# A change to a kernel

A Trainium2 kernel in raw Bass. Each change is traced through the code before it is run; then its result is given, and at the end why.

## The inputs

From the reference program:

~~~python
kernel_name = 'mk_xattn_ffn_d1_seqx_r8_7290b5'
~~~

The reference program's inputs, by name, type and shape:

~~~text
x: float32 [64, 64, 128]
ctx_1024: float32 [64, 64, 128]
L0_xattn_ln_g: float32 [128]
L0_xattn_ln_b: float32 [128]
L0_xattn_cln_g: float32 [128]
L0_xattn_cln_b: float32 [128]
L0_xattn_Wq: float32 [128, 1024]
L0_xattn_Wkv: float32 [128, 128]
L0_xattn_Wo: float32 [1024, 128]
L0_xattn_Wff1: float32 [128, 1024]
L0_xattn_Wff2: float32 [512, 128]
L0_ffn_ln1_g: float32 [128]
L0_ffn_ln1_b: float32 [128]
L0_ffn_ln2_g: float32 [128]
L0_ffn_ln2_b: float32 [128]
L0_ffn_wq: float32 [128, 128]
L0_ffn_bq: float32 [128]
L0_ffn_wk: float32 [128, 128]
L0_ffn_bk: float32 [128]
L0_ffn_wv: float32 [128, 128]
L0_ffn_bv: float32 [128]
L0_ffn_wo: float32 [128, 128]
L0_ffn_bo: float32 [128]
L0_ffn_gate_w: float32 [128, 8]
L0_ffn_gate_b: float32 [8]
L0_ffn_w1: float32 [8, 128, 512]
L0_ffn_b1: float32 [8, 512]
L0_ffn_w2: float32 [8, 512, 128]
L0_ffn_b2: float32 [8, 128]
~~~

## The kernel

This version passes the check below. Parts that the changes do not touch are left out, as marked.

~~~python
from contextlib import ExitStack
import concourse.bass as bass
from concourse import mybir
from concourse.alu_op_type import AluOpType as ALU
F32 = mybir.dt.float32
I32 = mybir.dt.int32
ACT = mybir.ActivationFunctionType
AX_X = mybir.AxisListType.X
P = 128
SEQ = 64
PER_TILE = P // SEQ
TILES = 4
GT = TILES * P
GB = GT // SEQ
HEADS = 16
HP = HEADS // 2
D1 = 64
D2 = P // HEADS
FF = 512
FC = FF // P
EXPERTS = 8
BLOCK = 128
BA = BLOCK // P
WIDE = 128
EPS = 1e-5
SCALE1 = float(D1) ** -0.5
SCALE2 = float(D2) ** -0.5
LN_G, LN_B, CLN_G, CLN_B, LN1_G, LN1_B, LN2_G, LN2_B, BQ, BK = range(10)
EW1, EW2, EB1, EB2, EN = 0, FF, FF + FC * P, FF + FC * P + FC, FF + FC * P + FC + P
RN, RT, RI, ROW = 0, P, 2 * P, 2 * P + 1
SLOTS = 6
def psum_uses(attn1, attn2, prepare, route):
    uses = []
# ... lines 34 to 39 left out
    if attn1:
        uses += [f"Q{h}" for h in range(1, HP)]
    for p in range(TILES):
        if attn1 and p:
            uses += [f"o1a{p - 1}", f"o1b{p - 1}"]
        if attn2 and p == 0:
            uses += ["H", "k2", "q2", "v2a", "v2b"]
        if attn1:
            uses += [f"fh{p}", f"fg{p}"]
        if attn2 and p:
            uses += [f"o2{p - 1}"]
    if attn1:
# ... lines 52 to 64 left out
    placed, bank = [], 0
    for name in uses:
        placed.append((name, bank))
        if not (attn1 and name in (f"o2{TILES - 1}", "O", "P")):
            bank = 1 - bank
    return placed
MIDDLE_VECTOR_STEPS = 41
class Step:
    def __init__(self, g, attn1, attn2, prepare, route, before):
        self.g, self.attn1, self.attn2, self.prepare, self.route = g, attn1, attn2, prepare, route
        self.uses = psum_uses(attn1, attn2, prepare, route)
        self.used = [before(0), before(1)]
    def bank(self, name):
        return dict(self.uses)[name]
    def full(self, name):
        bank = self.bank(name)
        return self.used[bank] + [n for n, b in self.uses if b == bank].index(name) + 1
    def item1(self, p):
        return TILES * self.g + p
    def item2(self, p):
        return TILES * (self.g - 1) + p
def wait(engine, semaphore, value):
    if isinstance(value, int) and value <= 0:
        return
    engine.wait_ge(semaphore, value)
def build(nc, x, ctx_in, wq1, wk1, wv1, wo1, wff1, wff2, wq2, wk2, wv2, wo2, vectors, bv, bo, gate_w,
# ... lines 91 to 97 left out
    sorted_in = nc.dram_tensor("sorted_in", [idle_at + BLOCK, ROW], F32, kind="Internal").ap()
    es = ExitStack()
    with es:
        def sb(name, shape, dt=F32):
            return es.enter_context(nc.sbuf_tensor(name, shape, dt))
        def ps(name, shape):
            return es.enter_context(nc.psum_tensor(name, shape, F32))
        def sem(name):
            return es.enter_context(nc.semaphore(name))
# ... lines 107 to 147 left out
        prob2 = sb("prob2", [P, HEADS, SEQ])
        pT1 = sb("pT1", [P, HP, P])
        pT2 = sb("pT2", [P, HP, P])
# ... lines 151 to 154 left out
        hnT = sb("hnT", [P, GT])
        q2T = sb("q2T", [P, GT])
        k2T = sb("k2T", [P, GT])
        v2block = sb("v2block", [P, GB, HP + WIDE // (PER_TILE * 2 * D2) - 1, 2, D2])
        kspread = sb("kspread", [P, 2, PER_TILE, HEADS, SEQ])
        o2 = sb("o2", [P, TILES, P])
        o2T = q2T
        h2T = hnT
        max1 = sb("max1", [P, HEADS])
        max2 = sb("max2", [P, HEADS])
        sum1 = sb("sum1", [P, HEADS])
        sum2 = sb("sum2", [P, HEADS])
        inv1 = sb("inv1", [P, HEADS])
        inv2 = sb("inv2", [P, HEADS])
        rows_out = sb("rows_out", [P, TILES, ROW])
        logits = sb("logits", [P, TILES, EXPERTS])
        chosen_wide = sb("chosen_wide", [P, WIDE])
# ... lines 172 to 196 left out
        def from_buffer(buffer, at, shape):
            names = "abcd"[:len(buffer.shape) - 1]
            flat = buffer[:].rearrange(f"p {' '.join(names)} -> p ({' '.join(names)})")
            if len(shape) == 1:
                return flat[:, at:at + shape[0]]
            return flat[:, at:at + shape[0] * shape[1]].rearrange("p (a b) -> p a b", a=shape[0])
# ... lines 203 to 210 left out
        shared = [ps(f"shared{i}", [P, GT]) for i in range(2)]
# ... lines 212 to 225 left out
        dve_done = sem("dve_done")
        bank_full = [sem(f"bank_full{i}") for i in range(2)]
        bank_free = [sem(f"bank_free{i}") for i in range(2)]
# ... lines 229 to 233 left out
        score2_full = sem("score2_full")
        score2_free = sem("score2_free")
        exp2_done = sem("exp2_done")
        inv2_ready = sem("inv2_ready")
        prob2_ready = sem("prob2_ready")
        tr_full = sem("tr_full")
        tr_free = sem("tr_free")
        tanh_done = sem("tanh_done")
# ... lines 242 to 245 left out
        positions_ready = sem("positions_ready")
# ... lines 247 to 260 left out
        FIRST = dict(attn1=True, attn2=False, prepare=True, route=False)
        SECOND = dict(attn1=True, attn2=True, prepare=True, route=False)
        MID = dict(attn1=True, attn2=True, prepare=True, route=True)
        LAST = dict(attn1=True, attn2=True, prepare=False, route=True)
        DRAIN = dict(attn1=False, attn2=True, prepare=False, route=True)
        ROUTE = dict(attn1=False, attn2=False, prepare=False, route=True)
        def in_bank(kind, b):
            return sum(bank == b for _, bank in psum_uses(**kind))
        def first_step():
            return Step(0, before=lambda b: 1, **FIRST)
        def second_step():
            return Step(1, before=lambda b: 1 + in_bank(FIRST, b), **SECOND)
        def at_middle(g, b):
            return 1 + in_bank(FIRST, b) + in_bank(SECOND, b) + (g - 2) * in_bank(MID, b)
        def middle_step(g):
            return Step(g, before=lambda b: at_middle(g, b), **MID)
        def last_step():
            return Step(groups - 1, before=lambda b: at_middle(groups - 1, b), **LAST)
        def drain_step():
            return Step(groups, before=lambda b: at_middle(groups - 1, b) + in_bank(LAST, b), **DRAIN)
        def route_step():
            return Step(groups + 1, before=lambda b: at_middle(groups - 1, b) + in_bank(LAST, b)
                        + in_bank(DRAIN, b), **ROUTE)
        def wait_read(engine, s, name):
            engine.wait_ge(bank_free[s.bank(name)], s.full(name))
        def group_rows(rows, g):
            return rows[:, bass.ds(g * TILES, TILES), :] if not isinstance(g, int) else \
                rows[:, g * TILES:(g + 1) * TILES, :]
        def run_pipeline(engine, body):
            body(first_step())
            body(second_step())
            with engine.Fori(2, groups - 1) as g:
                body(middle_step(g))
            body(last_step())
            body(drain_step())
            body(route_step())
        def transposes_before(s):
            if isinstance(s.g, int) and s.g == 0:
                return 0
            return TILES + (s.g - 1) * 2 * TILES
# ... lines 301 to 311 left out
        def tr_index(s, which, p):
            return transposes_before(s) + tr_order[(s.attn1, s.attn2)].index((which, p))
        def mid_bank(slot, c):
            at = c // 2 * GT + c % 2 * BLOCK
            return (score1, score2)[slot][:].rearrange("p h j -> p (h j)")[:, at:at + BLOCK]
        def turned_bank(slot):
            return transposed[:].rearrange("p h c -> p (h c)")[:, slot % 2 * GT:slot % 2 * GT + BLOCK]
        def y_bank(slot):
            return shared[slot % 2][:, 0:BLOCK]
        block = es.enter_context(nc.Block())
        WEIGHTS_IN = 16 * 16
        def for_blocks(engine, run):
            for s in range(SLOTS):
                run(s, s, 1)
            with engine.Fori(1, blocks // SLOTS) as i:
                for slot in range(SLOTS):
                    run(SLOTS * i + slot, slot, i + 1)
            for s in range(blocks // SLOTS * SLOTS, blocks):
                run(s, s % SLOTS, s // SLOTS + 1)
        def put_filling(engine, some):
            engine.wait_ge(filling_at_ready, 1)
            for e in some:
                at = engine.value_load(filling_at[0:1, e:e + 1], min_val=0, max_val=idle_at - BLOCK)
                engine.dma_start(sorted_in[bass.ds(at, BLOCK), :].rearrange("(p a) d -> p a d", p=P),
                                 filling[:]).then_inc(filled, 16)
# ... lines 337 to 364 left out
            def load_block(s, slot, nth):
                wait(sp, y_ready, s - SLOTS + 1)
                at = sp.value_load(block_at_i[0:1, bass.ds(s, 1)], min_val=0, max_val=idle_at)
                sp.dma_start(block_rows[slot], sorted_in[bass.ds(at, BLOCK), :].rearrange(
                    "(p a) d -> p a d", p=P)).then_inc(block_in[slot], 16)
# ... lines 370 to 377 left out
        def _(pool):
            steps = [0]
            def step(ins):
                steps[0] += 1
                ins.then_inc(const_step, 1)
                pool.wait_ge(const_step, steps[0])
            nc.gpsimd.memset(ident[:], 0.0)
            nc.gpsimd.memset(head_mask[:], 1.0)
# ... lines 386 to 391 left out
            nc.gpsimd.memset(chosen_wide[:], 0.0)
            nc.gpsimd.memset(gw_s[:], 0.0)
            step(nc.gpsimd.memset(below[:], 1.0))
            step(nc.gpsimd.affine_select(out=ident[:], in_=ident[:], compare_op=ALU.not_equal, fill=1.0,
                                         base=0, pattern=[[-1, P]], channel_multiplier=1))
            step(nc.gpsimd.affine_select(out=head_mask[:], in_=head_mask[:], compare_op=ALU.is_ge, fill=0.0,
                                         base=0, pattern=[[-D2, HEADS]], channel_multiplier=1))
# ... lines 399 to 413 left out
            def spread(s, p):
                for b in range(PER_TILE):
                    at = (PER_TILE * p + b) * SEQ
                    ins = nc.gpsimd.tensor_tensor(
                        kspread[:, p % 2, b], k2T[:, None, at:at + SEQ].to_broadcast([P, HEADS, SEQ]),
                        head_mask[:, :, None].to_broadcast([P, HEADS, SEQ]), ALU.mult)
                ins.then_inc(spread_ready, 1)
            def normalise(prob, inv, inv_ready, count, ready):
                pool.wait_ge(inv_ready, count + 1)
                nc.gpsimd.tensor_tensor(prob[:], prob[:], inv[:, :, None].to_broadcast([P, HEADS, SEQ]),
                                        ALU.mult).then_inc(ready, 1)
            def inverse_root(which, n, ready, count, done):
                pool.wait_ge(ready, count)
                nc.gpsimd.tensor_tensor(rstd[which][:, 0:n], var[which][:, 0:n], minus_half[:, 0:n],
                                        ALU.pow).then_inc(done, 1)
            for turn, n in ((1, 2 * TILES), (2, TILES)):
                inverse_root("next", n, next_var_ready, turn, next_rstd_ready)
            def scatter(s):
                for t in range(TILES):
                    nc.gpsimd.indirect_dma_start(
                        out=sorted_in, out_offset=bass.IndirectOffsetOnAxis(ap=position_i[:, t:t + 1], axis=0),
                        in_=rows_out[:, t, :], in_offset=None).then_inc(scattered, 16)
            def body(s):
                if not (s.attn1 or s.attn2):
                    pool.wait_ge(positions_ready, groups)
                    scatter(s)
                    return
                if s.attn2:
                    for turn in (1, 2):
                        inverse_root("rows", TILES, var_ready, 3 * (s.g - 1) + turn, rstd_ready)
                    wait_read(pool, s, "k2")
                    spread(s, 0)
                for p in range(TILES):
                    if s.attn2 and p:
                        normalise(prob2, inv2, inv2_ready, s.item2(p - 1), prob2_ready)
                    if s.prepare and p in (1, 3):
                        inverse_root("next", 2 * TILES if p == 1 else TILES, next_var_ready,
                                     2 * (s.g + 1) + (p + 1) // 2, next_rstd_ready)
                    if s.attn1:
                        normalise(prob1, inv1, inv1_ready, s.item1(p), prob1_ready)
                    if s.attn2 and p + 1 < TILES:
                        if p:
                            pool.wait_ge(score2_full, s.item2(p - 1) + 1)
                        spread(s, p + 1)
                if s.attn2:
                    if s.route:
                        pool.wait_ge(positions_ready, s.g - 1)
                    normalise(prob2, inv2, inv2_ready, s.item2(TILES - 1), prob2_ready)
                    if s.route:
                        scatter(s)
                    inverse_root("rows", TILES, var_ready, 3 * s.g, rstd_ready)
            run_pipeline(pool, body)
            def block_out(s, slot, nth):
                pool.wait_ge(block_in[slot], 16 * nth)
                pool.wait_ge(expert_w_ready, s + 1)
                wait(pool, y_ready, s)
                rest = block_rows[slot][:, :, RT:RT + P]
                nc.gpsimd.tensor_tensor(rest, rest, expert_w[slot][:, None, EB2:EB2 + P].to_broadcast([P, BA, P]),
                                        ALU.add).then_inc(rest_ready, 1)
                if not (isinstance(s, int) and s == 0):
                    store(s - 1, (slot - 1) % SLOTS)
            def store(s, slot):
                for a in range(BA):
                    nc.gpsimd.indirect_dma_start(
                        out=out, out_offset=bass.IndirectOffsetOnAxis(ap=token_i[:, slot, a:a + 1], axis=0),
                        in_=y_rows[slot][:, a, :], in_offset=None, bounds_check=tokens - 1,
                        oob_is_err=False).then_inc(out_stored[slot], 16)
            for_blocks(pool, block_out)
            pool.wait_ge(y_ready, blocks)
            store(blocks - 1, (blocks - 1) % SLOTS)
        @block.scalar
        def _(act):
            def take(s, name):
                act.wait_ge(bank_full[s.bank(name)], s.full(name))
                return shared[s.bank(name)]
            def affine(to, bank, gain, bias):
                return nc.scalar.activation(to[:], bank[:], ACT.Identity, bias=vec[:, bias:bias + 1],
                                            scale=vec[:, gain:gain + 1])
            def free(s, name, ins):
                ins.then_inc(bank_free[s.bank(name)], 1)
            def copy_out(which, to, s, p):
                act.wait_ge(tr_full, tr_index(s, which, p) + 1)
                nc.scalar.copy(to[:, 0:HP // 2, :], transposed[:, 0:HP // 2, :])
                nc.scalar.copy(to[:, HP // 2:, :], transposed[:, HP // 2:, :]).then_inc(tr_free, 1)
            def out1(s, p):
                for b in range(PER_TILE):
                    bank = take(s, f"o1{'ab'[b]}{p}")
                    at = p * P + b * SEQ
                    free(s, f"o1{'ab'[b]}{p}",
                         nc.scalar.copy(oT[:, :, at:at + SEQ], bank[:].rearrange("p (h i) -> p h i", h=HP)))
            def out2(s, p):
                bank = take(s, f"o2{p}")[:, 0:PER_TILE * P].rearrange("p (h b c) -> p h b c", h=HP, b=PER_TILE)
                to = o2[:, p, :].rearrange("p (h c) -> p h c", h=HP)
                nc.scalar.copy(to[0:SEQ], bank[0:SEQ, :, 0, :])
                free(s, f"o2{p}", nc.scalar.copy(to[SEQ:P], bank[SEQ:P, :, 1, :]))
            def normed(src, dst, at):
                for t in range(TILES):
                    last = nc.scalar.activation(dst[:, t, :], src[:, t, :], ACT.Identity,
                                                bias=shift_n["next"][:, at + t:at + t + 1],
                                                scale=rstd["next"][:, at + t:at + t + 1])
                return last
            def next_once(g):
                act.wait_ge(next_shift_ready, 2 * g + 1)
                normed(group_rows(x_s, g), xh, 0).then_inc(x_once, 1)
            def next_context(g):
                normed(group_rows(c_s, g), ch, TILES).then_inc(next_rows, 1)
            def next_twice(g):
                act.wait_ge(next_shift_ready, 2 * g + 2)
                normed(xh, xh, 0).then_inc(next_rows, 1)
            next_once(0)
            next_context(0)
            next_twice(0)
            act.wait_ge(weights_in, WEIGHTS_IN)
            act.wait_ge(const_ready, 1)
            for b, (to, gain, bias) in enumerate(((xnT, LN_G, LN_B), (cnT, CLN_G, CLN_B))):
                act.wait_ge(bank_full[b], 1)
                affine(to, shared[b], gain, bias).then_inc(bank_free[b], 1)
            act.wait_ge(rows_in, 32)
            def tanh(s, p):
                bank = take(s, f"fg{p}")
                nc.scalar.activation(tanh_g[:], bank[:], ACT.Tanh, scale=0.5).then_inc(tanh_done, 1)
            def route_in(s):
                bank = take(s, "R")[:, 0:2 * WIDE].rearrange("p (w n) -> p w n", w=2)
                free(s, "R", nc.scalar.copy(rank_count[:].rearrange("p w t e -> p w (t e)"),
                                            bank[:, :, 0:TILES * EXPERTS]))
            def body(s):
# ... lines 540 to 555 left out
                        free(s, f"Q{h}", nc.scalar.copy(qT[:, h, :], take(s, f"Q{h}")[:]))
                for p in range(TILES):
                    if s.attn1 and p:
                        out1(s, p - 1)
                    if s.attn1 and p:
                        tanh(s, p)
                    if s.attn2 and p == 0:
                        free(s, "H", affine(hnT, take(s, "H"), LN1_G, LN1_B))
                    if s.attn1:
                        act.wait_ge(score1_free, s.item1(p) + 1)
                        nc.scalar.activation(prob1[:], prob1[:], ACT.Exp, scale=SCALE1).then_inc(exp1_done, 1)
                    if s.attn2 and p == 0:
# ... lines 568 to 572 left out
                        copy_out("1", pT1, s, p)
                    if s.attn2 and p:
                        copy_out("2", pT2, s, p - 1)
                    if s.attn2:
                        act.wait_ge(score2_free, s.item2(p) + 1)
                        nc.scalar.activation(prob2[:], prob2[:], ACT.Exp, scale=SCALE2).then_inc(exp2_done, 1)
                    if s.attn2 and p:
                        out2(s, p - 1)
                    if s.attn1 and p:
                        copy_out("1", pT1, s, p)
                    if s.prepare and p == 1:
                        next_once(s.g + 1)
                    if s.prepare and p == 2:
                        next_context(s.g + 1)
                    if s.prepare and p == 3:
                        next_twice(s.g + 1)
                if s.attn1:
                    out1(s, TILES - 1)
                if s.attn2:
                    copy_out("2", pT2, s, TILES - 1)
                if s.attn2:
                    out2(s, TILES - 1)
                    free(s, "O", nc.scalar.copy(o2T[:], take(s, "O")[:]))
                if s.attn1:
                    free(s, "W", nc.scalar.copy(yT[:], take(s, "W")[:]))
# ... lines 598 to 605 left out
            def expert_weights(s, slot):
                wait(act, y_ready, s - SLOTS + 1)
                e = act.value_load(block_expert_i[0:1, bass.ds(s, 1)], min_val=0, max_val=EXPERTS - 1)
                nc.scalar.copy(expert_w[slot], expert_all[:, bass.ds(e, 1), :].rearrange("p e n -> p (e n)")).then_inc(
                    expert_w_ready, 1)
            def turned_in(s, slot):
                act.wait_ge(block_turned, s + 1)
                nc.scalar.activation(blockT[slot % 2], turned_bank(slot), ACT.Identity,
                                     bias=vec[:, LN2_B:LN2_B + 1], scale=vec[:, LN2_G:LN2_G + 1]).then_inc(block_T, 1)
            def block_ahead(s, slot, nth):
                if not (isinstance(s, int) and s >= blocks - 1):
                    turned_in(s + 1, (slot + 1) % SLOTS)
                if not (isinstance(s, int) and s >= blocks - 2):
                    expert_weights(s + 2, (slot + 2) % SLOTS)
            act.wait_ge(blocks_ready, 1)
            act.wait_ge(experts_in, 32)
            expert_weights(0, 0)
# ... lines 623 to 626 left out
        def _(dve):
            count = {"base": 0, "n": 0}
            def step(ins):
                count["n"] += 1
                ins.then_inc(dve_done, 1)
                dve.wait_ge(dve_done, count["base"] + count["n"])
            def statistics(which, tiles_of_rows, ready, count):
                for t, rows in enumerate(tiles_of_rows):
                    last = nc.vector.bn_stats(stat[which][:, t, :], rows)
                step(last)
                nc.vector.memset(carrier[:], 0.0)
                for t in range(len(tiles_of_rows)):
                    last = nc.vector.bn_aggr(mv[which][:, t, :], stat[which][:, t, :])
                step(last)
                n = len(tiles_of_rows)
                nc.vector.tensor_scalar(var[which][:, 0:n], mv[which][:, 0:n, 1], EPS, None, ALU.add).then_inc(ready, 1)
                dve.wait_ge(ready, count)
            def tiles_in(rows):
                return [rows[:, t, :] for t in range(TILES)]
            def norm(src, dst, count):
                statistics("rows", tiles_in(src), var_ready, count)
                dve.wait_ge(rstd_ready, count)
                for t in range(TILES):
                    last = nc.vector.tensor_scalar(dst[:, t, :], src[:, t, :], mv["rows"][:, t, 0:1],
                                                   rstd["rows"][:, t:t + 1], ALU.subtract, ALU.mult)
                return last
            def next_shift(n, count):
                dve.wait_ge(next_rstd_ready, count)
                nc.vector.scalar_tensor_tensor(out=shift_n["next"][:, 0:n], in0=mv["next"][:, 0:n, 0], scalar=-1.0,
                                               in1=rstd["next"][:, 0:n], op0=ALU.mult,
                                               op1=ALU.mult).then_inc(next_shift_ready, 1)
                dve.wait_ge(next_shift_ready, count)
            def next_first(g):
                statistics("next", tiles_in(group_rows(x_s, g)) + tiles_in(group_rows(c_s, g)), next_var_ready,
                           2 * g + 1)
            def next_second(g):
                dve.wait_ge(x_once, g + 1)
                dve.wait_ge(next_rows, 2 * g + 1)
                statistics("next", tiles_in(xh), next_var_ready, 2 * g + 2)
            def less_max(score, mx, prob, free_sem):
                step(nc.vector.reduce_max(mx[:], score[:], AX_X))
                nc.vector.tensor_tensor(prob[:], score[:], mx[:, :, None].to_broadcast([P, HEADS, SEQ]),
                                        ALU.subtract).then_inc(free_sem, 1)
            def invert_sum(prob, sm, inv, ready):
                step(nc.vector.reduce_sum(sm[:], prob[:], AX_X))
                nc.vector.reciprocal(inv[:], sm[:]).then_inc(ready, 1)
            dve.wait_ge(rows0_in, 32)
            next_first(0)
# ... lines 675 to 677 left out
            dve.wait_ge(weights_in, WEIGHTS_IN)
            nc.vector.tensor_scalar(wff2_s[:], wff2_s[:], 0.5, None, ALU.mult).then_inc(half_w, 1)
            dve.wait_ge(rows_in, 32)
            dve.wait_ge(const_ready, 1)
            def values2_in(s):
                for half, name in enumerate(("v2a", "v2b")):
                    dve.wait_ge(bank_full[s.bank(name)], s.full(name))
                    bank = shared[s.bank(name)][:].rearrange("p (b h c d) -> p b h c d", b=GB // 2, h=HP, c=2)
                    bias = bv_s[:].rearrange("p (h c d) -> p h c d", h=HP, c=2)
                    to = v2block[:, half * GB // 2:(half + 1) * GB // 2, 0:HP]
                    for c in range(2):
                        rows = slice(c * SEQ, (c + 1) * SEQ)
                        for b in range(GB // 2):
                            last = nc.vector.tensor_tensor(to[rows, b, :, c, :], bank[rows, b, :, c, :],
                                                           bias[rows, :, c, :], ALU.add)
                    last.then_inc(bank_free[s.bank(name)], 1)
            def gated(s, p):
                dve.wait_ge(tanh_done, s.item1(p) + 1)
                fg, fh = s.bank(f"fg{p}"), s.bank(f"fh{p}")
                ins = nc.vector.scalar_tensor_tensor(out=tanh_g[:], in0=tanh_g[:], scalar=1.0,
                                                     in1=shared[fg][:], op0=ALU.add, op1=ALU.mult)
                ins.then_inc(bank_free[fg], 1)
                wait_read(dve, s, f"fg{p}")
                ins = nc.vector.tensor_tensor(ffT[:, p, :], tanh_g[:], shared[fh][:], ALU.mult)
                ins.then_inc(bank_free[fh], 1)
            def choose():
                over = lmax[:, :, None].to_broadcast([P, TILES, EXPERTS])
                step(nc.vector.reduce_max(lmax[:], logits[:], AX_X))
                step(nc.vector.tensor_tensor(chosen, logits[:], over, ALU.is_equal))
                step(nc.vector.tensor_tensor(chosen, chosen, first_wins[:, None, :].to_broadcast([P, TILES, EXPERTS]),
                                             ALU.mult))
                step(nc.vector.reduce_max(lmax[:], chosen, AX_X))
                nc.vector.tensor_tensor(chosen, chosen, over, ALU.is_equal).then_inc(chosen_ready, 1)
            def positions(s):
                wait_read(dve, s, "R")
                dve.wait_ge(chosen_ready, s.g - 1)
                for t in range(TILES):
                    step(nc.vector.tensor_tensor(next_at[:, t + 1], next_at[:, t], rank_count[:, 1, t], ALU.add))
                step(nc.vector.tensor_tensor(spots[:], next_at[:, 0:TILES], rank_count[:, 0], ALU.add))
                step(nc.vector.tensor_tensor(spots[:], spots[:], chosen, ALU.mult))
                step(nc.vector.reduce_sum(position[:], spots[:], AX_X))
                nc.vector.tensor_copy(position_i[:], position[:]).then_inc(positions_ready, 1)
                step(nc.vector.tensor_copy(next_at[:, 0], next_at[:, TILES]))
            def body(s):
# ... lines 722 to 724 left out
                if s.attn2:
                    g = s.g - 1
                    dve.wait_ge(bank_full[s.bank("Y")], s.full("Y"))
                    ins = nc.vector.tensor_tensor(x1[:], group_rows(x_s, g),
                                                  shared[s.bank("Y")][:].rearrange("p (t d) -> p t d", t=TILES),
                                                  ALU.add)
                    ins.then_inc(bank_free[s.bank("Y")], 1)
                    wait_read(dve, s, "Y")
                    step(norm(x1, z, 3 * g + 1))
# ... lines 734 to 736 left out
                for p in range(TILES):
# ... lines 738 to 753 left out
                    if s.attn2:
                        dve.wait_ge(score2_full, s.item2(p) + 1)
                        less_max(score2, max2, prob2, score2_free)
                        dve.wait_ge(exp2_done, s.item2(p) + 1)
                        invert_sum(prob2, sum2, inv2, inv2_ready)
                    if s.prepare and p == 0:
                        next_first(s.g + 1)
                    if s.prepare and p == 1:
                        next_shift(2 * TILES, 2 * s.g + 3)
                    if s.prepare and p == 2:
                        next_second(s.g + 1)
                if s.attn2:
                    g = s.g - 1
                    dve.wait_ge(bank_full[s.bank("P")], s.full("P"))
                    ins = nc.vector.tensor_tensor(z[:], z[:], shared[s.bank("P")][:].rearrange(
                        "p (t d) -> p t d", t=TILES), ALU.add)
                    ins.then_inc(bank_free[s.bank("P")], 1)
                    wait_read(dve, s, "P")
                    wait(dve, scattered, 16 * TILES * (s.g - 1))
# ... lines 773 to 775 left out
                    nc.vector.tensor_tensor(rows_out[:, :, RT:RT + P], x1[:], z[:], ALU.add)
                    dve.wait_ge(bank_full[s.bank("L")], s.full("L"))
                    nc.vector.tensor_tensor(
                        logits[:], shared[s.bank("L")][:, 0:TILES * EXPERTS].rearrange("p (t e) -> p t e", t=TILES),
                        gb_s[:, None, :].to_broadcast([P, TILES, EXPERTS]), ALU.add).then_inc(
                            bank_free[s.bank("L")], 1)
                    wait_read(dve, s, "L")
# ... lines 783 to 826 left out
            def output(s, slot):
                dve.wait_ge(rest_ready, s + 1)
                dve.wait_ge(y_full, s + 1)
                nc.vector.tensor_tensor(y_rows[slot], y_bank(slot).rearrange("p (a d) -> p a d", a=BA),
                                        block_rows[slot][:, :, RT:RT + P], ALU.add).then_inc(y_ready, 1)
# ... lines 832 to 834 left out
        def _(pe):
            def claim(s, name):
                b = s.bank(name)
                wait(pe, bank_free[b], s.full(name) - 1)
                return shared[b]
            def done(s, name, ins):
                ins.then_inc(bank_full[s.bank(name)], 1)
            def turn(bank, rows):
                for t in range(TILES):
                    last = nc.tensor.transpose(bank[:, t * P:(t + 1) * P], rows[:, t, :], ident[:])
                return last
            def mm(to, lhsT, rhs, start=True, stop=True):
                return nc.tensor.matmul(to, lhsT, rhs, start=start, stop=stop)
            def rows_twice(to, T, b, w):
                for half in range(2):
                    last = mm(to[half * SEQ:(half + 1) * SEQ], T[:, b * SEQ:(b + 1) * SEQ], w)
                return last
            def scores1(s, p):
                wait(pe, score1_free, s.item1(p))
                for h in range(HP):
                    if p == 0 and h >= HP - 2:
                        wait_read(pe, s, f"Q{h}")
                    for b in range(PER_TILE):
                        at = p * P + b * SEQ
                        last = mm(score1[b * SEQ:(b + 1) * SEQ, 2 * h:2 * h + 2, :], qT[:, h, at:at + SEQ],
                                  kblock[:, PER_TILE * p + b])
                last.then_inc(score1_full, 1)
            def scores2(s, p):
                wait(pe, score2_free, s.item2(p))
                pe.wait_ge(spread_ready, s.item2(p) + 1)
                for half in range(2):
                    for b in range(PER_TILE):
                        at = p * P + b * SEQ
                        hs = slice(half * HEADS // 2, (half + 1) * HEADS // 2)
                        last = mm(score2[b * SEQ:(b + 1) * SEQ, hs, :], q2T[:, at:at + SEQ],
                                  kspread[:, p % 2, b, hs, :])
                last.then_inc(score2_full, 1)
            def turn_probs(which, s, p):
                prob, ready, item = (prob1, prob1_ready, s.item1(p)) if which == "1" else \
                    (prob2, prob2_ready, s.item2(p))
                pe.wait_ge(ready, item + 1)
                wait(pe, tr_free, tr_index(s, which, p))
                for h in range(HP):
                    last = nc.tensor.transpose(transposed[:, h, :], prob[:, 2 * h:2 * h + 2, :], ident[:])
                last.then_inc(tr_full, 1)
            def values1(s, p):
                pe.wait_ge(tr_free, tr_index(s, "1", p) + 1)
                for b in range(PER_TILE):
                    name = f"o1{'ab'[b]}{p}"
                    bank = claim(s, name)
                    done(s, name, mm(bank[:], vblock[:, PER_TILE * p + b], pT1[:, :, b * SEQ:(b + 1) * SEQ]))
            def values2(s, p):
                pe.wait_ge(tr_free, tr_index(s, "2", p) + 1)
                bank = claim(s, f"o2{p}")
                own = PER_TILE * 2 * D2
                for h in range(HP):
                    last = mm(bank[:, h * own:h * own + WIDE], pT2[:, h, :],
                              v2block[:, PER_TILE * p:PER_TILE * (p + 1), h:h + WIDE // own].rearrange(
                                  "p b h c d -> p h b (c d)"))
                done(s, f"o2{p}", last)
            pe.wait_ge(const_ready, 1)
            pe.wait_ge(next_rows, 2)
            for b, rows in enumerate((xh, ch)):
                turn(shared[b], rows).then_inc(bank_full[b], 1)
            pe.wait_ge(weights_in, WEIGHTS_IN)
            pe.wait_ge(half_w, 1)
            def body(s):
                def ranks():
                    pe.wait_ge(chosen_ready, s.g - 1)
                    bank = claim(s, "R")
                    mm(bank[:, 0:WIDE], below[:], chosen_wide[:])
                    done(s, "R", mm(bank[:, WIDE:2 * WIDE], ones[:, 0:P], chosen_wide[:]))
                if s.attn2:
                    if not s.attn1:
                        for b in range(2):
                            pe.wait_ge(bank_free[b], s.used[b])
                    done(s, "Y", turn(claim(s, "Y"), yT[:].rearrange("p (t d) -> p t d", t=TILES)))
                if s.attn1:
                    for b in range(2):
                        pe.wait_ge(bank_free[b], s.used[b])
                    done(s, "K", mm(claim(s, "K")[:], wk1_s[:].rearrange("p a d -> p (a d)"), cnT[:]))
                    bank = claim(s, "V")
# ... lines 917 to 928 left out
                def project2():
                    pe.wait_ge(hn_ready, s.g)
                    done(s, "H", turn(claim(s, "H"), hn))
                    wait_read(pe, s, "H")
                    done(s, "k2", mm(claim(s, "k2")[:], wk2_s[:], hnT[:]))
                    done(s, "q2", mm(claim(s, "q2")[:], wq2_s[:], hnT[:]))
                    for half, name in enumerate(("v2a", "v2b")):
                        bank = claim(s, name)
                        for b in range(GB // 2):
                            last = rows_twice(bank[:, b * P:(b + 1) * P], hnT, half * GB // 2 + b, wv2_s[:])
                        done(s, name, last)
                for p in range(TILES):
                    if s.attn1:
                        scores1(s, p)
                        if p:
                            values1(s, p - 1)
                    if s.attn2 and p == 0:
                        project2()
                    if s.attn1:
                        for name, at in ((f"fh{p}", 0), (f"fg{p}", FF)):
                            done(s, name, mm(claim(s, name)[:], wff1_s[:, at + p * P:at + (p + 1) * P], xnT[:]))
                    if s.attn2 and p:
                        turn_probs("2", s, p - 1)
                    if s.attn2:
                        if p == 0:
                            for name in ("v2a", "v2b"):
                                wait_read(pe, s, name)
                        scores2(s, p)
                        if p:
                            values2(s, p - 1)
                    if s.attn1:
                        turn_probs("1", s, p)
                if s.attn1:
                    values1(s, TILES - 1)
                if s.attn2:
                    turn_probs("2", s, TILES - 1)
                def w_part(chunks):
                    if s.attn1:
                        for c in chunks:
                            lhsT, rhs = (wff2_s[:, c, :], ffT[:, c, :]) if c < FC else \
                                (wo1_s[:, c - FC, :], oT[:, c - FC, :])
                            last = mm(shared[s.bank("W")][:], lhsT, rhs, start=(c == 0), stop=(c == FC + HP - 1))
                        if chunks[-1] == FC + HP - 1:
                            done(s, "W", last)
# ... lines 973 to 982 left out
                if s.attn2:
                    wait_read(pe, s, f"o2{TILES - 1}")
                    done(s, "O", turn(claim(s, "O"), o2))
                w_part(range(FC + 2, FC + 4))
# ... lines 987 to 1008 left out
            def turn_block(s, slot, nth):
                pe.wait_ge(block_in[slot], 16 * nth)
                wait(pe, block_T, s - 1)
                for a in range(BA):
                    last = nc.tensor.transpose(turned_bank(slot)[:, a * P:(a + 1) * P], block_rows[slot][:, a, RN:RN + P],
                                               ident[:])
                last.then_inc(block_turned, 1)
            def output(s, slot):
                wait(pe, y_ready, s - 1)
                w = expert_w[slot]
                for a in range(BA):
                    for c in range(FC):
                        if a == 0:
                            pe.wait_ge(mid_ready, FC * s + c + 1)
                        last = mm(y_bank(slot)[:, a * P:(a + 1) * P], mid[slot % 2][:, c, a * P:(a + 1) * P],
                                  w[:, EW2 + c * P:EW2 + (c + 1) * P], start=(c == 0), stop=(c == FC - 1))
                last.then_inc(y_full, 1)
# ... lines 1026 to 1041 left out
def kernel(**inputs):
# ... lines 1043 to 1064 left out
    for name, v in laid.items():
        v = np.ascontiguousarray(v)
        arrays[f"in_{name}"] = v
        args.append(nc.dram_tensor(f"in_{name}", v.shape, mybir.dt.from_np(v.dtype), kind="ExternalInput").ap())
    args.append(nc.dram_tensor("out_x", arrays["in_x"].shape, F32, kind="ExternalOutput").ap())
# ... lines 1070 to 1073 left out
~~~

## The check

Each version is built for the chip and then run in the instruction-level simulator with its race detector on. The run must end, and the outputs must be finite and agree with the reference within bounds. A version can fail by a data race, a semaphore race, a deadlock, NaN or inf, wrong values, a read of memory that it has not written, or a refusal by the build. The simulator fills memory that was never written with NaN and refuses most reads of bytes that still belong to an earlier tile.

## Change 1, to the kernel above

~~~diff
--- before.py
+++ after.py
@@ -22,6 +22,7 @@
 BLOCK = 128
 BA = BLOCK // P
 WIDE = 128
+PAIRS = 3
 EPS = 1e-5
 SCALE1 = float(D1) ** -0.5
 SCALE2 = float(D2) ** -0.5
@@ -40,12 +41,12 @@
     if attn1:
         uses += [f"Q{h}" for h in range(1, HP)]
     for p in range(TILES):
-        if attn1 and p:
-            uses += [f"o1a{p - 1}", f"o1b{p - 1}"]
         if attn2 and p == 0:
             uses += ["H", "k2", "q2", "v2a", "v2b"]
         if attn1:
-            uses += [f"fh{p}", f"fg{p}"]
+            uses += [f"fg{p}", f"fh{p}"]
+        if attn1 and p:
+            uses += [f"o1a{p - 1}", f"o1b{p - 1}"]
         if attn2 and p:
             uses += [f"o2{p - 1}"]
     if attn1:
@@ -155,7 +156,7 @@
         hnT = sb("hnT", [P, GT])
         q2T = sb("q2T", [P, GT])
         k2T = sb("k2T", [P, GT])
-        v2block = sb("v2block", [P, GB, HP + WIDE // (PER_TILE * 2 * D2) - 1, 2, D2])
+        v2block = sb("v2block", [P, GB, HP + PAIRS - 1, 2, D2 + 1])
         kspread = sb("kspread", [P, 2, PER_TILE, HEADS, SEQ])
         o2 = sb("o2", [P, TILES, P])
         o2T = q2T
@@ -163,7 +164,6 @@
         max1 = sb("max1", [P, HEADS])
         max2 = sb("max2", [P, HEADS])
         sum1 = sb("sum1", [P, HEADS])
-        sum2 = sb("sum2", [P, HEADS])
         inv1 = sb("inv1", [P, HEADS])
         inv2 = sb("inv2", [P, HEADS])
         rows_out = sb("rows_out", [P, TILES, ROW])
@@ -234,8 +234,6 @@
         score2_full = sem("score2_full")
         score2_free = sem("score2_free")
         exp2_done = sem("exp2_done")
-        inv2_ready = sem("inv2_ready")
-        prob2_ready = sem("prob2_ready")
         tr_full = sem("tr_full")
         tr_free = sem("tr_free")
         tanh_done = sem("tanh_done")
@@ -392,6 +390,8 @@
             nc.gpsimd.memset(chosen_wide[:], 0.0)
             nc.gpsimd.memset(gw_s[:], 0.0)
             step(nc.gpsimd.memset(below[:], 1.0))
+            for c in range(2):
+                step(nc.gpsimd.memset(v2block[c * SEQ:(c + 1) * SEQ, :, 0:HP, c, D2:D2 + 1], 1.0))
             step(nc.gpsimd.affine_select(out=ident[:], in_=ident[:], compare_op=ALU.not_equal, fill=1.0,
                                          base=0, pattern=[[-1, P]], channel_multiplier=1))
             step(nc.gpsimd.affine_select(out=head_mask[:], in_=head_mask[:], compare_op=ALU.is_ge, fill=0.0,
@@ -444,23 +444,20 @@
                     wait_read(pool, s, "k2")
                     spread(s, 0)
                 for p in range(TILES):
-                    if s.attn2 and p:
-                        normalise(prob2, inv2, inv2_ready, s.item2(p - 1), prob2_ready)
                     if s.prepare and p in (1, 3):
                         inverse_root("next", 2 * TILES if p == 1 else TILES, next_var_ready,
                                      2 * (s.g + 1) + (p + 1) // 2, next_rstd_ready)
+                    if s.route and p == TILES - 1:
+                        pool.wait_ge(positions_ready, s.g - 1)
                     if s.attn1:
                         normalise(prob1, inv1, inv1_ready, s.item1(p), prob1_ready)
+                    if s.route and p == TILES - 1:
+                        scatter(s)
                     if s.attn2 and p + 1 < TILES:
                         if p:
                             pool.wait_ge(score2_full, s.item2(p - 1) + 1)
                         spread(s, p + 1)
                 if s.attn2:
-                    if s.route:
-                        pool.wait_ge(positions_ready, s.g - 1)
-                    normalise(prob2, inv2, inv2_ready, s.item2(TILES - 1), prob2_ready)
-                    if s.route:
-                        scatter(s)
                     inverse_root("rows", TILES, var_ready, 3 * s.g, rstd_ready)
             run_pipeline(pool, body)
             def block_out(s, slot, nth):
@@ -501,11 +498,6 @@
                     at = p * P + b * SEQ
                     free(s, f"o1{'ab'[b]}{p}",
                          nc.scalar.copy(oT[:, :, at:at + SEQ], bank[:].rearrange("p (h i) -> p h i", h=HP)))
-            def out2(s, p):
-                bank = take(s, f"o2{p}")[:, 0:PER_TILE * P].rearrange("p (h b c) -> p h b c", h=HP, b=PER_TILE)
-                to = o2[:, p, :].rearrange("p (h c) -> p h c", h=HP)
-                nc.scalar.copy(to[0:SEQ], bank[0:SEQ, :, 0, :])
-                free(s, f"o2{p}", nc.scalar.copy(to[SEQ:P], bank[SEQ:P, :, 1, :]))
             def normed(src, dst, at):
                 for t in range(TILES):
                     last = nc.scalar.activation(dst[:, t, :], src[:, t, :], ACT.Identity,
@@ -530,6 +522,8 @@
                 affine(to, shared[b], gain, bias).then_inc(bank_free[b], 1)
             act.wait_ge(rows_in, 32)
             def tanh(s, p):
+                if p:
+                    wait_read(act, s, f"fh{p - 1}")
                 bank = take(s, f"fg{p}")
                 nc.scalar.activation(tanh_g[:], bank[:], ACT.Tanh, scale=0.5).then_inc(tanh_done, 1)
             def route_in(s):
@@ -556,8 +550,6 @@
                         free(s, f"Q{h}", nc.scalar.copy(qT[:, h, :], take(s, f"Q{h}")[:]))
                 for p in range(TILES):
                     if s.attn1 and p:
-                        out1(s, p - 1)
-                    if s.attn1 and p:
                         tanh(s, p)
                     if s.attn2 and p == 0:
                         free(s, "H", affine(hnT, take(s, "H"), LN1_G, LN1_B))
@@ -573,25 +565,24 @@
                         copy_out("1", pT1, s, p)
                     if s.attn2 and p:
                         copy_out("2", pT2, s, p - 1)
+                    if s.attn1 and p:
+                        out1(s, p - 1)
                     if s.attn2:
                         act.wait_ge(score2_free, s.item2(p) + 1)
                         nc.scalar.activation(prob2[:], prob2[:], ACT.Exp, scale=SCALE2).then_inc(exp2_done, 1)
-                    if s.attn2 and p:
-                        out2(s, p - 1)
                     if s.attn1 and p:
                         copy_out("1", pT1, s, p)
                     if s.prepare and p == 1:
                         next_once(s.g + 1)
                     if s.prepare and p == 2:
                         next_context(s.g + 1)
-                    if s.prepare and p == 3:
-                        next_twice(s.g + 1)
+                if s.attn2:
+                    copy_out("2", pT2, s, TILES - 1)
                 if s.attn1:
                     out1(s, TILES - 1)
-                if s.attn2:
-                    copy_out("2", pT2, s, TILES - 1)
-                if s.attn2:
-                    out2(s, TILES - 1)
+                if s.prepare:
+                    next_twice(s.g + 1)
+                if s.attn2:
                     free(s, "O", nc.scalar.copy(o2T[:], take(s, "O")[:]))
                 if s.attn1:
                     free(s, "W", nc.scalar.copy(yT[:], take(s, "W")[:]))
@@ -684,13 +675,28 @@
                     dve.wait_ge(bank_full[s.bank(name)], s.full(name))
                     bank = shared[s.bank(name)][:].rearrange("p (b h c d) -> p b h c d", b=GB // 2, h=HP, c=2)
                     bias = bv_s[:].rearrange("p (h c d) -> p h c d", h=HP, c=2)
-                    to = v2block[:, half * GB // 2:(half + 1) * GB // 2, 0:HP]
+                    to = v2block[:, half * GB // 2:(half + 1) * GB // 2, 0:HP, :, 0:D2]
                     for c in range(2):
                         rows = slice(c * SEQ, (c + 1) * SEQ)
                         for b in range(GB // 2):
                             last = nc.vector.tensor_tensor(to[rows, b, :, c, :], bank[rows, b, :, c, :],
                                                            bias[rows, :, c, :], ALU.add)
                     last.then_inc(bank_free[s.bank(name)], 1)
+            def out2(s, p):
+                dve.wait_ge(bank_full[s.bank(f"o2{p}")], s.full(f"o2{p}"))
+                bank = shared[s.bank(f"o2{p}")][:, 0:HP * PER_TILE * 2 * (D2 + 1)].rearrange(
+                    "p (h b c d) -> p h b c d", h=HP, b=PER_TILE, c=2)
+                inv = inv2[:].rearrange("p (h c) -> p h c", h=HP)
+                to = o2[:, p, :].rearrange("p (h c d) -> p h c d", h=HP, c=2)
+                for b in range(PER_TILE):
+                    rows = slice(b * SEQ, (b + 1) * SEQ)
+                    last = nc.vector.reciprocal(inv[rows], bank[rows, :, b, :, D2])
+                step(last)
+                for b in range(PER_TILE):
+                    rows = slice(b * SEQ, (b + 1) * SEQ)
+                    last = nc.vector.tensor_tensor(to[rows], bank[rows, :, b, :, 0:D2],
+                                                   inv[rows][:, :, :, None].to_broadcast([SEQ, HP, 2, D2]), ALU.mult)
+                last.then_inc(bank_free[s.bank(f"o2{p}")], 1)
             def gated(s, p):
                 dve.wait_ge(tanh_done, s.item1(p) + 1)
                 fg, fh = s.bank(f"fg{p}"), s.bank(f"fh{p}")
@@ -698,6 +704,7 @@
                                                      in1=shared[fg][:], op0=ALU.add, op1=ALU.mult)
                 ins.then_inc(bank_free[fg], 1)
                 wait_read(dve, s, f"fg{p}")
+                dve.wait_ge(bank_full[fh], s.full(f"fh{p}"))
                 ins = nc.vector.tensor_tensor(ffT[:, p, :], tanh_g[:], shared[fh][:], ALU.mult)
                 ins.then_inc(bank_free[fh], 1)
             def choose():
@@ -754,8 +761,8 @@
                     if s.attn2:
                         dve.wait_ge(score2_full, s.item2(p) + 1)
                         less_max(score2, max2, prob2, score2_free)
-                        dve.wait_ge(exp2_done, s.item2(p) + 1)
-                        invert_sum(prob2, sum2, inv2, inv2_ready)
+                        if p:
+                            out2(s, p - 1)
                     if s.prepare and p == 0:
                         next_first(s.g + 1)
                     if s.prepare and p == 1:
@@ -763,6 +770,7 @@
                     if s.prepare and p == 2:
                         next_second(s.g + 1)
                 if s.attn2:
+                    out2(s, TILES - 1)
                     g = s.g - 1
                     dve.wait_ge(bank_full[s.bank("P")], s.full("P"))
                     ins = nc.vector.tensor_tensor(z[:], z[:], shared[s.bank("P")][:].rearrange(
@@ -871,7 +879,7 @@
                 last.then_inc(score2_full, 1)
             def turn_probs(which, s, p):
                 prob, ready, item = (prob1, prob1_ready, s.item1(p)) if which == "1" else \
-                    (prob2, prob2_ready, s.item2(p))
+                    (prob2, exp2_done, s.item2(p))
                 pe.wait_ge(ready, item + 1)
                 wait(pe, tr_free, tr_index(s, which, p))
                 for h in range(HP):
@@ -886,10 +894,10 @@
             def values2(s, p):
                 pe.wait_ge(tr_free, tr_index(s, "2", p) + 1)
                 bank = claim(s, f"o2{p}")
-                own = PER_TILE * 2 * D2
+                own = PER_TILE * 2 * (D2 + 1)
                 for h in range(HP):
-                    last = mm(bank[:, h * own:h * own + WIDE], pT2[:, h, :],
-                              v2block[:, PER_TILE * p:PER_TILE * (p + 1), h:h + WIDE // own].rearrange(
+                    last = mm(bank[:, h * own:(h + PAIRS) * own], pT2[:, h, :],
+                              v2block[:, PER_TILE * p:PER_TILE * (p + 1), h:h + PAIRS].rearrange(
                                   "p b h c d -> p h b (c d)"))
                 done(s, f"o2{p}", last)
             pe.wait_ge(const_ready, 1)
@@ -940,12 +948,10 @@
                 for p in range(TILES):
                     if s.attn1:
                         scores1(s, p)
-                        if p:
-                            values1(s, p - 1)
                     if s.attn2 and p == 0:
                         project2()
                     if s.attn1:
-                        for name, at in ((f"fh{p}", 0), (f"fg{p}", FF)):
+                        for name, at in ((f"fg{p}", FF), (f"fh{p}", 0)):
                             done(s, name, mm(claim(s, name)[:], wff1_s[:, at + p * P:at + (p + 1) * P], xnT[:]))
                     if s.attn2 and p:
                         turn_probs("2", s, p - 1)
@@ -954,14 +960,16 @@
                             for name in ("v2a", "v2b"):
                                 wait_read(pe, s, name)
                         scores2(s, p)
-                        if p:
-                            values2(s, p - 1)
+                    if s.attn1 and p:
+                        values1(s, p - 1)
+                    if s.attn2 and p:
+                        values2(s, p - 1)
                     if s.attn1:
                         turn_probs("1", s, p)
+                if s.attn2:
+                    turn_probs("2", s, TILES - 1)
                 if s.attn1:
                     values1(s, TILES - 1)
-                if s.attn2:
-                    turn_probs("2", s, TILES - 1)
                 def w_part(chunks):
                     if s.attn1:
                         for c in chunks:
~~~

### Trace

1. The hunks, in order.
- New constant `PAIRS = 3`.
- `psum_uses`: `fg{p}` now precedes `fh{p}`; `o1a/o1b{p-1}` move behind them. Bank assignment of `shared[0/1]` shifts.
- `v2block` becomes `[P, GB, HP + PAIRS - 1, 2, D2 + 1]`.
- `sum2`, `inv2_ready`, `prob2_ready` removed.
- GpSimd: two memsets of 1.0 into column `D2` of `v2block`.
- GpSimd body: `normalise(prob2, ...)` removed; the `positions_ready` wait and `scatter` move into the loop at `p == TILES - 1`.
- ScalarE: `out2` removed; `tanh` gains `wait_read(act, s, f"fh{p - 1}")`; `out1` moves behind `copy_out("2")`; `next_twice` moves after the loop; tail order swapped.
- VectorE: `values2_in` writes `0:D2` only; new `out2` reads the `o2{p}` bank, writes `inv2`, `o2`; `gated` waits on `bank_full[fh]`; the `exp2_done` wait and `invert_sum(prob2...)` are replaced by `out2(s, p - 1)`; `out2(s, TILES - 1)` added after the loop.
- TensorE: `turn_probs("2")` waits on `exp2_done`; `values2` uses `own = PER_TILE * 2 * (D2 + 1)` and `PAIRS`; `fg` before `fh`; `values1`, `values2` moved; tail order swapped.

2. Constants: P = 128, SEQ = 64, PER_TILE = 2, HP = 8, D2 = 8, GT = 512, GB = 8. `shared[i]` is `[128, 512]` fp32.

3. Old `values2`: own = 2·2·8 = 32, output `bank[:, h*32 : h*32 + 128]`. At h = 7 that is 224:352, inside 512. The old `v2block` had 8 + 4 − 1 = 11 pair slots and h:h+4 ended at 11.

4. New `values2`: own = 2·2·9 = 36. Output `bank[:, h * own:(h + PAIRS) * own]`, width 108. h = 0: 0:108; h = 3: 108:216; h = 7: 252:360. All within 512 columns, one bank; the Trainium skill, page "PSUM — Partial Sum Buffer", limits one matmul output to one bank of 512 fp32. The moving operand is 3 × 2 × 18 = 108 elements, matching. h:h+3 ends at 10 = HP + PAIRS − 1. Dims `h`, `b`, `(c d)` make three free dims; `(c d)` merges because c steps 9 elements over d of 9. Each later matmul has `start=True` and overwrites the surplus columns of the former; the same page says matmuls start and complete in program order. Columns 0:288 end up with each pair's own block, and `out2` reads `0:HP * PER_TILE * 2 * (D2 + 1)` = 0:288.

5. Who writes the `v2block` bytes that `values2` reads? It reads all 128 partitions, both c, all 9 columns, pair slots 0 to 9. `values2_in` writes only rows `c*SEQ:(c+1)*SEQ` of half c, columns 0:8, slots 0:8. The new memsets write the same diagonal rows at column 8. The off-diagonal halves and slots 8, 9 are written by no printed line. In the passing version the off-diagonal halves had to be zero, since the contraction over 128 partitions would otherwise mix the two heads of a pair. The memset run has lines 386 to 391 left out, between `memset(head_mask...)` and `memset(chosen_wide...)`; the zero fill is not printed. The diff leaves those lines unchanged, so whether a fill covers the enlarged shape is not decided by printed lines.

6. Ordering of the new memsets: they follow `step(nc.gpsimd.memset(below[:], 1.0))`, which waits on `const_step` for that instruction's completion, and each new memset is itself a `step`. `steps[0]` counts them automatically. The earlier plain memsets precede that waited step, as `ident` does before its `affine_select`. TensorE begins with `pe.wait_ge(const_ready, 1)`; the increment is in left-out lines. Start partitions 0 and 64 are quadrant starts.

7. Arithmetic: rows c·64.. of `pT2[:, h, :]` hold head 2h+c's exponentials over keys; the ones column at those rows gives the sum in `bank[rows, h, b, c, 8]`. `out2` takes rows b·64.. with batch block b, reciprocal, then multiplies. `to` is `[64, 8, 2, 8]`, `inv` `[64, 8, 2]`. The sum includes exp(0) = 1, so it is nonzero. Each instruction has one PSUM tensor input, and VectorE may read PSUM. `step(last)` orders reciprocal before multiply.

8. The added `step` changes the `dve_done` count. `step` waits `dve_done >= count["base"] + count["n"]`. In the loop `Fori(2, groups - 1)` the body is traced once, and `MIDDLE_VECTOR_STEPS = 41` is untouched by the diff. Removed per step: `invert_sum(prob2...)`, one `step`, four times. Added: `out2`, one `step`, at p = 1, 2, 3 and once after the loop: four. The count stays 41.

9. `inv2` reuse: `out2(p-1)`'s multiply reads `inv2`; the next `out2` reciprocal rewrites it. Between them in the loop lies `less_max`, whose `step` waits on `dve_done`. For the last pair: `out2(s, 2)` at p = 3, then `out2(s, 3)` directly (behind `out2` in the VectorE loop, `prepare` acts only at p = 0, 1, 2). The wait between is `bank_full` of `o2{3}`. Does it order the multiply of `out2(2)`? TensorE's claim for `o2{3}` waits `bank_free[b] >= full − 1` on its own bank. Tail order of uses is in left-out lines 52 to 64; unchanged, it places `o1a3`, `o1b3` and `o2{3}` after `o22`. With alternation, the use two after `o22` claims that bank and so waits for the multiply's increment before `o2{3}` is issued if `o1a3, o1b3` come first (`values1(s, TILES - 1)` is printed ahead). In DRAIN (no attn1) `o22` and `o23` are adjacent on different banks, and no such chain exists: only VectorE queue order remains.

10. `prob2` rewrite: `less_max(p)` writes `prob2` on VectorE after `score2_full >= item2(p) + 1`. The reader of the former content is `turn_probs("2", s, p - 1)`, issued on TensorE before `scores2(s, p)`, whose last matmul increments `score2_full`. In-order matmul completion closes it, for p = 0 as well through the tail transpose. The Exp of p−1 precedes that transpose via `exp2_done`.

11. Deadlock check at p = 1, MID. TensorE: scores1(1), fg1, fh1, turn2(0), scores2(1), values1(0), values2(0), turn1(1). Bank order fg1, fh1, o1a0, o1b0, o20 matches `psum_uses`. ScalarE: tanh(1), exp1, copy_out 2(0), out1(0), exp2(1), copy_out 1(1). o1a0 needs fg1 freed by `gated(1)`; o20 needs o1a0 freed by `out1`, which precedes exp2(1) and needs nothing from `out2`. VectorE `out2(0)` follows `less_max` and needs o20 full: met. The position of `gated` and `tr_order` (lines 301 to 311, 738 to 753) is left out; the printed transposition order on TensorE and ScalarE, 1(0), 2(0), 1(1), ..., 1(3), 2(3), is the same as before.

12. `tanh_g`: the new `wait_read(act, fh{p-1})` orders the Tanh write after `gated(p-1)`'s last read; `bank_full[fh]` orders the `fh` read now that it fills second.

13. `scatter` moved: at p = 3, after `positions_ready >= s.g - 1`. VectorE waits `scattered` before rewriting `rows_out`. `kspread` keeps its `score2_full` wait. `spread(s, 1)` at p = 0 overwrites slot 1, read by the previous step's scores2(3); `wait_read(pool, "k2")` follows it in TensorE order. `next_twice` still waits `next_shift_ready`, and `xh` statistics precede that shift.

14. Weighing. No printed line gives a certain fault. The riskiest new access is the reciprocal into `inv2` in `out2(s, TILES - 1)` of the drain step, a same-engine write after read, where only the in-order VectorE queue stands behind the preceding multiply; the Trainium skill, page "VectorE: DVE Perf Modes", warns of read-after-write, not of this direction. Next is the unprinted zero fill of `v2block`, then the unseen tail order. The forecast is a pass, with a data race the likeliest alternative.

Verdict before the run: it passes the check (chance of passing: 57 in 100).

### Result

The version failed with a data race.

~~~text
RaceCondition: Single-core race (core 0)
WRITE(inv2) without proper synchronization with prior op READ(inv2) which is DVE instruction #1212, but this WRITE is only synchronized with DVE instructions through #1211.
Prior Instruction I-3015 : DVE TensorTensor wait:S[dve_done]>=312 out=[dt.float32@o2_set+256:[[512, 64], [1, 128]]] in=[dt.float32@shared1_set:[[512, 64], [36, 8], [9, 2], [1, 8]], dt.float32@inv2_set:[[16, 64], [1, 16], [0, 8]]] op=AluOpType.mult 
Current Instruction I-3018 : DVE Reciprocal wait:S[bank_full0]>=170 out=[dt.float32@inv2_set:[[16, 64], [1, 16]]] in=[dt.float32@shared0_set+8:[[512, 64], [36, 8], [9, 2]]] 
~~~

## Trying a fix

Step 9 found this fault. Prior I-3015 (`o2_set+256`, `dve_done>=312`) is `out2(s, 2)`'s multiply, #1212; current I-3018 (`bank_full0>=170`) is `out2(s, 3)`'s first reciprocal, ordered only through #1211. Waiting for the multiply's `bank_free` increment inside `out2` supplies the order without changing `MIDDLE_VECTOR_STEPS`.

~~~diff
--- before.py
+++ after.py
@@ -698,4 +698,5 @@
                                                    inv[rows][:, :, :, None].to_broadcast([SEQ, HP, 2, D2]), ALU.mult)
                 last.then_inc(bank_free[s.bank(f"o2{p}")], 1)
+                wait_read(dve, s, f"o2{p}")
             def gated(s, p):
                 dve.wait_ge(tanh_done, s.item1(p) + 1)
~~~

Each `out2` now waits until its last multiply has freed the bank, so no later reciprocal can overtake a read of `inv2`. The increment waited for comes from VectorE itself, so no cycle arises, and `dve_done` counts stay as they are. Later increments on that bank follow the counted one through the claims. What remains is a hidden fault in the drain tail, the block phase or the values, where the fill of `v2block` is not printed; a pass is likely. Chance of passing: 86 in 100.

The patched version passed the check.

The run confirms that the order from `out2(s, 2)` to the next reciprocal was missing, and that no second fault appears in the check; the patched version was not run on a chip. The patch cures the fault and keeps the whole change. All four `out2` calls now wait for their last multiply, though the fault needs only one wait, before `out2(s, TILES - 1)`. That place would do as well.

## Why change 1 failed

The rule comes from the message: for this race detector, a VectorE write after a VectorE read needs a wait or an explicit drain that covers the reader, and queue order does not count.

Before the change the reader of `inv2` was GpSimd's `normalise`. Its `prob2_ready` held back `turn_probs("2", s, p - 1)`, which TensorE issues before `scores2(s, p)`, and VectorE waited on `score2_full` before it wrote `inv2` again.

Harm on a chip is unsettled. The Trainium skill, page "VectorE: DVE Perf Modes", measures stale data for a read-after-write.

The trace in hindsight. Step 9 reached the exact pair and ended with "only VectorE queue order remains". Step 14 called it the riskiest new access and still forecast a pass, because the cited page "warns of read-after-write, not of this direction". That discounted an open suspicion without a wait to close it, and assumed that the race detector accepts queue order for a write after a read.

The reader that the message names is the first of the two multiplies of `out2(s, 2)`, for rows 0 to 63, and it increments nothing. The last multiply of `out2` increments only `bank_free`, and VectorE waited on neither that count nor `dve_done` before the next reciprocal. The finding of step 9 should therefore have decided the verdict, and "No printed line gives a certain fault" was the wrong conclusion to draw from it.

The counts in steps 3, 4 and 8 recount correctly. The unprinted zero fill of step 5 was no fault in the simulator: the patched version adds only a wait and passes.

To carry over. When a helper that writes and then reads one scratch tile on VectorE is called twice in a row, find the semaphore wait that covers the first call's last read before the second call's write, in every pipeline step including the drain. If only queue order is left, forecast a race from this check.
